# A change to a kernel

A Trainium2 kernel in raw Bass. Each change is traced through the code before it is run; then its result is given, and at the end why.

## The inputs

From the reference program:

~~~python
kernel_name = 'mk_adj_ffn_d2_adj_r2_1663c5'
~~~

The reference program's inputs, by name, type and shape:

~~~text
x: float32 [128, 64, 128]
adj: int32 [64, 64]
L0_gnn_w_qkv: float32 [128, 384]
L0_gnn_ln1_g: float32 [128]
L0_gnn_ln1_b: float32 [128]
L0_gnn_ln2_g: float32 [128]
L0_gnn_ln2_b: float32 [128]
L0_gnn_w1: float32 [128, 128]
L0_gnn_b1: float32 [128]
L0_gnn_w2: float32 [128, 128]
L0_gnn_b2: float32 [128]
L0_ffn_ln1_w: float32 [128]
L0_ffn_ln2_w: float32 [128]
L0_ffn_wq: float32 [128, 128]
L0_ffn_wk: float32 [64, 128]
L0_ffn_wv: float32 [64, 128]
L0_ffn_wo: float32 [128, 128]
L0_ffn_router_w: float32 [8, 128]
L0_ffn_w1: float32 [8, 341, 128]
L0_ffn_w2: float32 [8, 128, 341]
L0_ffn_w3: float32 [8, 341, 128]
L1_gnn_W1: float32 [128, 128]
L1_gnn_W2: float32 [128, 128]
L1_gnn_W3: float32 [128, 128]
L1_ffn_Wg: float32 [128, 8]
L1_ffn_bg: float32 [8]
L1_ffn_W1: float32 [8, 128, 512]
L1_ffn_b1: float32 [8, 512]
L1_ffn_W2: float32 [8, 512, 128]
L1_ffn_b2: float32 [8, 128]
~~~

## The kernel

This version passes the check below. Parts that the changes do not touch are left out, as marked.

~~~python
from collections import namedtuple
from contextlib import ExitStack
import concourse.bass as bass
from concourse import mybir
F32 = mybir.dt.float32
BF16 = mybir.dt.bfloat16
I32 = mybir.dt.int32
ALU = mybir.AluOpType
ACT = mybir.ActivationFunctionType
AX = mybir.AxisListType
FRAMES, NODES, C = 128, 64, 128
PAIRS = FRAMES // 2
PG = 4
GROUPS = PAIRS // PG
GT = PG * 128
PB = 2 * PG
EPS_LN = 1e-5
# ... lines 18 to 20 left out
NE = 8
HID1 = 341
HID2 = 512
TILE = 256
CAP = PAIRS * 128 + TILE
HALF = TILE // 2
FULL = 2 * PAIRS * 128 // TILE - 1
TILES = FULL + (2 * PAIRS * 128 + NE * (HALF - 1)) // HALF - 2 * FULL
UN = 4
# ... lines 30 to 36 stand in the diff
LISTS = 2 * (NE + 1)
FULL_K = PAIRS * 128 // TILE - 1
TILES_K = FULL_K + (PAIRS * 128 + NE * (HALF - 1)) // HALF - 2 * FULL_K
# ... lines 40 to 43 left out
class Signal:
    def __init__(self, sem, per):
        self.sem, self.per = sem, per
    def now(self, g, j=0):
        return self.sem, (g + 3) * self.per + (j + 1)
    def before(self, g, j=None, turns=1):
        return self.sem, (g + 3 - turns) * self.per + (self.per if j is None else j + 1)
def take_semaphore(ctx, nc, name):
    sem = ctx.enter_context(nc.semaphore(name))
    TAKEN.append(sem)
    return sem
# ... lines 55 to 66 left out
def open_signals(eng, signals):
    for s in signals:
        eng.sem_inc(s.sem, 3 * s.per)
# ... lines 70 to 74 left out
def skewed(eng, step, first=2, ahead=2):
# ... lines 76 to 89 left out
def runs_batch(t):
    return not isinstance(t, int) or 0 <= t < GROUPS // 2
def row_bcast(vec, rows=128):
    n = vec.shape[-1]
    return bass.AP(vec.tensor, vec.offset, [[0, rows], [1, n]])
def build(nc, A, out):
    TAKEN.clear()
    with ExitStack() as ctx:
        def sb(name, shape, dt=F32):
            return ctx.enter_context(nc.sbuf_tensor(name, shape, dt))
# ... lines 100 to 111 left out
        nobody = sb("nobody", [128, TRASH // 128, ROW])
# ... lines 113 to 123 left out
        fill_sem = ctx.enter_context(nc.semaphore("fill_sem"))
        later_sem = ctx.enter_context(nc.semaphore("later_sem"))
        nobody_sem = ctx.enter_context(nc.semaphore("nobody_sem"))
        psum = ctx.enter_context(nc.psum_tensor("psum", [128, 8, 512], F32))
        banks = [psum[:, i, :] for i in range(8)]
        x_dram = A["x"].rearrange("(t f) n c -> (f n) t c", f=2)
        out_dram = out[0:FRAMES].rearrange("(t f) n c -> (f n) t c", f=2)
        out_rows = out.rearrange("f n c -> (f n) c")
        list1 = nc.dram_tensor("dispatch1", ((NE + 1) * CAP, ROW), F32, kind="Internal").ap()
        list2 = nc.dram_tensor("dispatch2", (LISTS * CAP, ROW), F32, kind="Internal").ap()
        shapes = dict(wqkv=[128, 2 * C], wo=[128, 128], wr=[128, NE], lnw=[128, 1], ln2w=[128, 1], rope=[128, 2, D1],
                      kvsel=[128, KV1],
                      causal32=[128, NODES], w1=[128, C], w2=[128, C], w3=[128, C], wg=[128, NE], bg=[128, NE])
        W = {n: sb("W_" + n, shape) for n, shape in shapes.items()}
        def behind(sp):
            for i in range(1, 4):
                n = PAIRS // 4
                sp.dma_start(x[:, n * i:n * i + n, :], x_dram[:, n * i:n * i + n, :]).then_inc(x_sem, 16)
            for tile, src in [(rev[:, :], A["c_rev"]), (ids[:, :], A["c_ids"]), (tri32[:, :], A["c_tri"]),
                              (trash[:, :], A["c_trash"]), (le[:, :, :], A["c_le"]), (iota[:, :, :].rearrange("t a i -> t (a i)"), row_bcast(A["c_iota"]))]:
                sp.dma_start(tile, src).then_inc(const_sem, 16)
            sp.dma_start(iota2[:, :, :].rearrange("t a i -> t (a i)"), row_bcast(A["c_iota2"])).then_inc(later_sem, 16)
            sp.dma_start(starts[:, :, :].rearrange("t k e -> t (k e)"), row_bcast(A["c_starts"])).then_inc(later_sem, 16)
            loads = [(W["wqkv"][:, :], A["c_wqkv"]), (W["kvsel"][:, :], A["c_kvsel"]), (W["wo"][:, :], A["c_wo"]),
# ... lines 148 to 150 left out
                     (W["w3"][:, :], A["L1_gnn_W3"]), (W["wg"][:, :], A["L1_ffn_Wg"]), (W["bg"][:, :], row_bcast(A["L1_ffn_bg"]))]
            for tile, src in loads:
                sp.dma_start(tile, src).then_inc(later_sem, 16)
            sp.wait_ge(nobody_sem, 2)
            for rows, spare in ((list1, NE), (list2, NE), (list2, 2 * NE + 1)):
                tiles = rows.rearrange("(a t p) c -> a p t c", t=2, p=128)
                for i in range(SPARE):
                    n = 2 * (NE + i)
                    sp.dma_start(tiles[spare * CAP // TILE + i], nobody[:, n:n + 2, :]).then_inc(fill_sem, 16)
            sp.wait_ge(fill_sem, 16 * 3 * SPARE)
        early = dict(x_dram=x_dram, first=first_sem, proj=proj_sem, x0=x0_sem, x1=x1_sem, x=x_sem, ffn=ffn_sem, const=const_sem,
# ... lines 162 to 168 stand in the diff
        with ExitStack() as attention_ctx:
            sizes = dict(s=1024, pt=1024, v0=1088, v1=1088, y=GT, yT=GT, sq=GT, fT=GT)
            common = {n: attention_ctx.enter_context(nc.sbuf_tensor("common_" + n, [128, size], F32)) for n, size in sizes.items()}
            attention = attention_parts(attention_ctx, nc, W, x, vn, psum, banks, c, T, state, list1, early, (later_sem, 16 * 15), common, ahead, A["c_wall1"])
            phase_gnn0(nc, A, x, c, banks, behind, early, attention, common)
# ... lines 174 to 180 stand in the diff
        dve.wait_ge(*w)
    dve.sem_inc(gate.sem, 1)
    for p in range(PG):
        dve.bn_stats(st[:, p, :], src(p)).then_inc(bn.sem, 1)
    dve.wait_ge(*bn.now(g, PG - 1))
    dve.sem_inc(gate.sem, 1)
# ... lines 187 to 190 left out
def phase_gnn0(nc, A, x, c, banks, behind, early, attention, common):
    ident, identb, half, maskb, adj, nobody = (c[n] for n in "ident identb half maskb adj nobody".split())
    with ExitStack() as ctx:
        def sb(name, shape, dt=F32):
            return ctx.enter_context(nc.sbuf_tensor("g0_" + name, shape, dt))
        def sig(name, per=1):
            return Signal(take_semaphore(ctx, nc, "g0_" + name), per)
        wqkv = sb("wqkv", [128, 3 * C])
        hsel = sb("hsel", [128, H0 // 2])
        w1 = sb("w1", [128, C])
# ... lines 201 to 213 left out
        vs = [common[n][:, :].rearrange("m (f hp h2 d) -> m f hp h2 d", f=2 * PG, hp=4, h2=2) for n in ("v0", "v1")]
# ... lines 215 to 227 left out
        gate = sig("gate")
# ... lines 229 to 240 left out
        dve_signals = [bn0, ag0, ve0_ready, bn1, ag1, ve1_ready, bn2, ag2, ve2_ready, off_ready, mx_ready,
                       s_ready, rc_ready, o_ready, t_ready, n1_ready, u_ready, n2_ready]
        xn_ready = sig("xn_ready", PG)
        xT_ready, q_ready, k_ready = sig("xT_ready"), sig("q_ready", 4), sig("k_ready", 4)
        v_ready, e_ready, pt_ready = sig("v_ready", 2), sig("e_ready", PG), sig("pt_ready", PG)
# ... lines 246 to 775 left out
class Routing:
    def __init__(self, ctx, nc, name, consts, state):
        def sb(n, shape, dt=F32):
            return ctx.enter_context(nc.sbuf_tensor(f"{name}_{n}", shape, dt))
        def sig(n, per=1):
            return Signal(take_semaphore(ctx, nc, f"{name}_{n}"), per)
        self.c, self.state = consts, state
        self.lg = sb("lg", [128, PB, NE])
        self.eq = sb("eq", [128, PB, NE])
        self.m = sb("m", [128, 2, PB])
# ... lines 786 to 793 stand in the diff
        self.pos = [sb(f"pos{i}", [128, 2, PB], I32) for i in range(2)]
# ... lines 795 to 808 stand in the diff
        self.pool_signals = [self.tagged]
    def tensor_logits(self, pe, bank, flatT, wr, half):
        lo = NE * PG * half
        for p in range(PG):
            i = pe.matmul(bank[:, lo + NE * p:lo + NE * p + NE], flatT[:, 128 * p:128 * p + 128], wr[:, :],
                          start=(p == 0 and half == 0), stop=True, skip_group_check=True)
        i.then_inc(self.pe_logits.sem, 1)
    def tensor_rank(self, pe, t, bank):
        pe.wait_ge(*self.both_ready.now(t))
# ... lines 818 to 821 left out
        for q in range(PB):
            m = self.both[:, q, :]
            i = pe.matmul(r[:, NE * (q + 1):NE * (PB + 1)], self.c["ones"][:, :],
# ... lines 825 to 831 stand in the diff
        rev = bass.AP(c["rev"], 0, [c["rev"][:, :].ap[0], [0, PB], [1, NE]])
        s = self.step
        dve.wait_ge(*self.pe_logits.now(2 * t + 1))
        bv = bank[:, 0:NE * PB].rearrange("t (p e) -> t p e", p=PB)
        if self.state.get("bias") is not None:
# ... lines 837 to 841 left out
        src = self.lg[:, :, :]
        n = 1
        for k in range(2):
# ... lines 845 to 859 left out
            if k == 0:
                dve.wait_ge(*s.now(t, n - 1))
                dve.scalar_tensor_tensor(out=self.eq[:, :, :].rearrange("t p e -> t (p e)"),
                                         in0=self.oh[:, 0, :, :].rearrange("t p e -> t (p e)"), scalar=-1e30,
                                         in1=self.lg[:, :, :].rearrange("t p e -> t (p e)"),
                                         op0=ALU.mult, op1=ALU.add).then_inc(s.sem, 1)
                n += 1
                src = self.eq[:, :, :]
        dve.wait_ge(*s.now(t, n - 1))
# ... lines 869 to 905 stand in the diff
        dve.wait_ge(*self.pe_rank.now(t))
        dve.wait_ge(*s.before(t))
        b = base[:, :]
        dve.tensor_tensor(self.rows[:, :, :], bank[:, 64:64 + NE * (PB + 1)].rearrange("t (p e) -> t p e", e=NE),
                          bass.AP(b.tensor, b.offset, [b.ap[0], [0, PB + 1], [1, NE]]), ALU.add).then_inc(s.sem, 1)
        dve.wait_ge(*s.now(t, 0))
        dve.tensor_copy(base[:, :], self.rows[:, PB, :]).then_inc(s.sem, 1)
# ... lines 913 to 927 left out
    def pool_tag(self, pool, t, flat):
        pool.wait_ge(*self.tagged.before(t, turns=2))
        pool.wait_ge(*self.step.now(t, 4))
        pool.sem_inc(self.gate.sem, 1)
        pool.tensor_copy(flat[:, :, C], self.c["ids"][:, bass.ds(t * PB, PB)]).then_inc(self.tagged.sem, 1)
        pool.tensor_copy(flat[:, :, C + 1], self.key[:, 0, :]).then_inc(self.tagged.sem, 1)
# ... lines 934 to 939 stand in the diff
            at = 2 * PB * t + n
            if at >= OUT:
                pool.wait_ge(self.landed[at % OUT], self.sent(at - OUT, at % OUT))
            pool.indirect_dma_start(out=dest, out_offset=bass.IndirectOffsetOnAxis(ap=self.pos[t % 2][:, k, p:p + 1], axis=0),
                                    in_=flat[:, p, :], in_offset=None).then_inc(self.landed[at % OUT], 16)
# ... lines 945 to 947 left out
class Tables:
    links = 28
    lists = NE + 1
    def __init__(self, ctx, nc):
        def sb(n, shape, dt=F32):
            return ctx.enter_context(nc.sbuf_tensor("tab_" + n, shape, dt))
        self.tail = sb("tail", [128, NE], I32)
        self.cneg = sb("cneg", [128, NE])
        self.ti, self.tj = sb("ti", [128, NE], I32), sb("tj", [128, NE], I32)
        self.tf, self.th = sb("tf", [128, NE]), sb("th", [128, NE])
        self.first, self.own = sb("first", [128, NE + 1]), sb("own", [128, NE + 1])
        self.step = sb("step", [128, 2, NE])
        self.left, self.cumleft = sb("left", [128, NE]), sb("cumleft", [128, NE])
        self.cm, self.cum = sb("cm", [128, NE, NE]), sb("cum", [128, NE])
        self.ge, self.go = sb("ge", [128, TILES, NE]), sb("go", [128, TILES, NE])
        self.ei, self.off = sb("ei", [128, TILES]), sb("off", [128, TILES])
        self.rv = sb("rv", [128, TILES])
        self.table = sb("table", [128, 2, TILES], I32)
    def signals(self, ctx, nc, name):
        self.chain, self.filled = [take_semaphore(ctx, nc, f"{name}_{n}") for n in ("chain", "filled")]
    def vector(self, dve, c, base, counted):
# ... lines 969 to 971 left out
        th, first, own, step, left, cumleft = self.th, self.first, self.own, self.step, self.left, self.cumleft
        ge, go, ei, off, rv, table = self.ge, self.go, self.ei, self.off, self.rv, self.table
        HPE = CAP // HALF
# ... lines 975 to 1005 left out
        for kind, lo, hi, ends in kinds:
            then(dve.tensor_tensor(ge[:, lo:hi, :], each_expert(iota[:, 0, lo:hi], hi - lo), each_tile(ends[:, :], hi - lo), ALU.is_ge))
        then(dve.tensor_reduce(ei[:, :], ge[:, :, :], AX.X, ALU.add))
        for kind, lo, hi, ends in kinds:
# ... lines 1010 to 1017 left out
        nobody = c["nobody"]
# ... lines 1019 to 1025 left out
    def __init__(self, ctx, nc, name, consts, base, bias):
        def sb(n, shape, dt=F32):
            return ctx.enter_context(nc.sbuf_tensor(f"{name}_{n}", shape, dt))
        def sig(n, per=1):
            return Signal(take_semaphore(ctx, nc, f"{name}_{n}"), per)
        self.c, self.base, self.bias = consts, base, bias
        self.lg = sb("lg", [128, PB, NE])
        self.eq = sb("eq", [128, PB, NE])
        self.m = sb("m", [128, 2, PB])
        self.key = sb("key", [128, 2, PB])
        self.oh = sb("oh", [128, 2, PB, NE], BF16)
        self.d = sb("d", [128, 2, PB])
        self.rows = sb("rows", [128, 2, PB + 1, NE])
        self.pick = sb("pick", [128, 2, PB, NE])
        self.posf = sb("posf", [128, 2, PB])
        self.pos = [sb(f"pos{i}", [128, 2, PB], I32) for i in range(2)]
        self.step = sig("step", 12)
        self.d_ready = sig("d_ready")
        self.e_ready = sig("e_ready")
        self.pstep = sig("pstep", 5)
        self.pe_logits = sig("pe_logits")
        self.pe_rank = sig("pe_rank")
        self.gate = sig("gate")
        self.landed = [take_semaphore(ctx, nc, f"{name}_landed{i}") for i in range(OUT)]
        self.tagged = sig("tagged")
        self.dve_signals = [self.step, self.d_ready, self.pstep]
        self.act_signals = [self.e_ready]
        self.pe_signals = [self.pe_logits, self.pe_rank]
        self.pool_signals = [self.tagged]
    def tensor_logits(self, pe, bank, flatT, wr, half):
        lo = NE * PG * half
# ... lines 1057 to 1074 left out
        def over_e(ap):
            return bass.AP(ap.tensor, ap.offset, [ap.ap[0], [1, PB], [0, NE]])
# ... lines 1077 to 1082 left out
        src = self.lg[:, :, :]
# ... lines 1084 to 1109 left out
    def scalar_exp(self, act, t, flat):
        act.wait_ge(*self.d_ready.now(t))
        act.activation(flat[:, :, C + 1], self.d[:, t % 2, :], ACT.Exp).then_inc(self.e_ready.sem, 1)
# ... lines 1113 to 1151 left out
class SplitTables:
    links = 28
    lists = LISTS
    def __init__(self, ctx, nc):
        def sb(n, shape, dt=F32):
            return ctx.enter_context(nc.sbuf_tensor("stab_" + n, shape, dt))
        self.base = sb("base", [128, 2, NE])
        self.tail = sb("tail", [128, 2, NE], I32)
        self.cneg = sb("cneg", [128, 2, NE])
        self.ti, self.tj = sb("ti", [128, 2, NE], I32), sb("tj", [128, 2, NE], I32)
        self.tf, self.th = sb("tf", [128, 2, NE]), sb("th", [128, 2, NE])
        self.first, self.own = sb("first", [128, 2, NE + 1]), sb("own", [128, 2, NE + 1])
        self.step = sb("step", [128, 2, 2, NE])
        self.left, self.cumleft = sb("left", [128, 2, NE]), sb("cumleft", [128, 2, NE])
        self.cm, self.cum = sb("cm", [128, 2, NE, NE]), sb("cum", [128, 2, NE])
        self.ge, self.go = sb("ge", [128, 2, TILES_K, NE]), sb("go", [128, 2, TILES_K, NE])
        self.ei, self.off = sb("ei", [128, 2, TILES_K]), sb("off", [128, 2, TILES_K])
        self.table = sb("table", [128, 2, 2 * TILES_K], I32)
    def signals(self, ctx, nc, name):
        self.chain, self.filled = [take_semaphore(ctx, nc, f"{name}_{n}") for n in ("chain", "filled")]
    def vector(self, dve, c, counted):
        dve.wait_ge(*counted)
        le, iota, starts, base = c["le"], c["iota2"], c["starts"], self.base
        tail, cneg, ti, tj, tf, cm, cum = self.tail, self.cneg, self.ti, self.tj, self.tf, self.cm, self.cum
        th, first, own, step, left, cumleft = self.th, self.first, self.own, self.step, self.left, self.cumleft
# ... lines 1177 to 1208 left out
        for kind, lo, hi, ends in kinds:
# ... lines 1210 to 1213 left out
        for kind, lo, hi, ends in kinds:
# ... lines 1215 to 1218 left out
        at, ex = [table[:, i, :].rearrange("t (k n) -> t k n", k=2) for i in range(2)]
        then(dve.tensor_tensor(at, off[:, :, :], iota[:, 1:3, :], ALU.add))
        then(dve.tensor_scalar(ex, ei[:, :, :], float(NE - 1), None, ALU.min))
    def sync(self, sp, c, rows_in):
        nobody = c["nobody"]
        sp.wait_ge(self.chain, 1)
        for k in range(2):
            for e in range(NE):
                row = sp.value_load(self.tail[0:1, k, e:e + 1], min_val=0, max_val=(LISTS - 1) * CAP)
                sp.dma_start(rows_in[bass.ds(row, TILE), :].rearrange("(t p) c -> p t c", t=2), nobody[:, 2 * e:2 * e + 2, :])\
                  .then_inc(self.filled, 16)
        sp.wait_ge(self.filled, 16 * 2 * NE)
class Ahead:
    def __init__(self, ctx, nc, name, width):
        self.w = ctx.enter_context(nc.sbuf_tensor(f"{name}_w", [128, width], F32))
        self.xg = ctx.enter_context(nc.sbuf_tensor(f"{name}_xg", [128, 2, ROW], F32))
        self.probe = ctx.enter_context(nc.sbuf_tensor(f"{name}_probe", [128, 1], F32))
        self.loaded = {n: ctx.enter_context(nc.semaphore(f"{name}_{n}_loaded")) for n in ("m1", "m2")}
    def sync(self, sp, name, T, R, wall, rows_in):
        sp.wait_ge(T.chain, T.links)
        at = sp.value_load(T.table[0:1, 0, 0:1], min_val=0, max_val=T.lists * (CAP // HALF) - 2)
        ex = sp.value_load(T.table[0:1, 1, 0:1], min_val=0, max_val=NE - 1)
        sp.dma_start(self.w[:, 0:wall.shape[-1]], wall[bass.ds(ex, 1), :, :].rearrange("a p n -> p (a n)")).then_inc(self.loaded[name], 16)
        for t in range(GROUPS // 2 - 2, GROUPS // 2):
            R.wait_landed(sp, t)
        sp.dma_start(self.xg[:, :, :], rows_in.rearrange("(a p) c -> a p c", p=HALF)[bass.ds(at, 2), :, :].rearrange("a p c -> p a c"))\
          .then_inc(self.loaded[name], 16)
Parts = namedtuple("Parts", "prepare_pool prepare_dve open_pool open_dve open_act open_pe tensor scalar scalar_end vector "
                   "vector_end gpsimd gpsimd_end sync hT_ready")
def attention_parts(ctx, nc, W, x, vn, psum, banks, c, T, state, dest, early, later, common, ahead, wall):
    ident, identb, half = c["ident"], c["identb"], c["half"]
    def sb(name, shape, dt=F32):
        return ctx.enter_context(nc.sbuf_tensor("a1_" + name, shape, dt))
    def sig(name, per=1):
        return Signal(take_semaphore(ctx, nc, "a1_" + name), per)
    FR = 2 * PG
    REP = H1 // KV1
    HQK = 2 * H1 + 2 * KV1
# ... lines 1257 to 1269 left out
    vs = [sb(f"v{i}", [128, FR, KV1, D1 + 1]) for i in range(2)]
# ... lines 1271 to 1277 left out
    flat = [common[n][:, 0:PB * ROW].rearrange("n (p c) -> n p c", p=PB) for n in ("v0", "v1")]
    fT = common["fT"]
    gate, act_gate = sig("gate"), sig("act_gate")
    setup = take_semaphore(ctx, nc, "a1_setup")
    R = Routing(ctx, nc, "a1r", c, state)
# ... lines 1283 to 1287 left out
    rc_ready, y_ready = sig("rc_ready"), sig("y_ready", 4)
    x2_ready, ms_ready = sig("x2_ready"), sig("ms_ready")
    dve_signals = [bn, part, vs_ready, inv_ready, in_ready, vn_ready, turned, r_ready, mx_ready, s_ready,
                   rc_ready, y_ready, x2_ready, ms_ready] + R.dve_signals
    hT_ready, v_ready, e_ready, pt_ready = sig("hT_ready"), sig("v_ready", 4), sig("e_ready", 2), sig("pt_ready", 2)
    q_ready, k_ready = sig("q_ready", 2), sig("k_ready", 2)
    yT_ready, fT_ready = sig("yT_ready"), sig("fT_ready")
    h_ready, sq_ready, flat_ready = sig("h_ready", PG), sig("sq_ready", PG), sig("flat_ready", PG)
    act_signals = [hT_ready, v_ready, e_ready, pt_ready, q_ready, k_ready, yT_ready, fT_ready,
                   h_ready, sq_ready, flat_ready] + R.act_signals
    root_ready = sig("root_ready")
# ... lines 1299 to 1303 left out
    bT, bP0, bP1, bR, bS0, bS1, bO0, bO1 = banks
# ... lines 1305 to 1326 left out
        dve.tensor_scalar(state["base"][:, :], c["rev"][:, :], -float(CAP), float(NE * CAP), ALU.mult, ALU.add).then_inc(made, 1)
# ... lines 1328 to 1476 left out
    def scalar(act, tail):
# ... lines 1478 to 1547 left out
        def out_flat(i, t, b):
# ... lines 1549 to 1553 left out
            for p in range(PG):
                act.activation(flat[b // 2][:, PG * (b % 2) + p, 0:C], vt(i, p), ACT.Copy, scale=root[:, 2, p:p + 1]).then_inc(flat_ready.sem, 1)
# ... lines 1556 to 1560 left out
            act.activation(fT[:, :], bT[:, :], ACT.Copy, scale=ln2w[:, 0:1]).then_inc(fT_ready.sem, 1)
        def step(g, b, h):
# ... lines 1563 to 1568 stand in the diff
            exp(g, 1)
            if g == 0:
# ... lines 1571 to 1581 left out
    def vector(dve, x_ready, tail):
# ... lines 1583 to 1621 left out
                def halves(t):
                    u = t[:, a, 2 * H1 * n:, :]
                    return bass.AP(u.tensor, u.offset, [u.ap[0], [64, 2], [0 if n else 128, 2], [1, 64]])
# ... lines 1625 to 1669 left out
        def step(g, b, h):
# ... lines 1671 to 1675 left out
            soft(g, 1)
            if g == 0:
# ... lines 1678 to 1683 stand in the diff
            rotated(g + 1, 0)
# ... lines 1685 to 1691 stand in the diff
            norm(g)
            if g == 0:
# ... lines 1694 to 1696 left out
    def gpsimd(pool):
        def roots(g):
            if not runs_root(g):
                return
            lo, hi = (0 if runs(g + 2) else 2), (3 if runs(g - 2) else 2)
# ... lines 1702 to 1708 left out
            pool.tensor_tensor(root[:, lo:hi, :], pin[:, lo:hi, :], cube[:, lo:hi, :], ALU.pow).then_inc(root_ready.sem, 1)
        def step(g, b, h):
            roots(g)
            if b % 2 == 0 and runs_batch(h - 2):
                R.pool_tag(pool, h - 2, flat[h % 2])
                R.pool_scatter(pool, h - 2, 0, 6, flat[h % 2], dest)
            if b % 2 == 1 and runs_batch(h - 2):
# ... lines 1716 to 1726 stand in the diff
        T.sync(sp, c, dest)
        ahead.sync(sp, "m1", T, R, wall, dest)
    return Parts(prepare_pool, prepare_dve, open_pool, open_dve, open_act, open_pe, tensor, scalar, scalar_end, vector,
                 vector_end, gpsimd, gpsimd_end, sync, hT_ready)
def phase_experts(nc, banks, c, T, state, rows_in, rows_out, wall, name, x, late, scale, ahead):
    chunks, HID = CH1, HID1
    NK = len(chunks)
# ... lines 1734 to 1736 left out
    with ExitStack() as ctx:
        def sb(n, shape, dt=F32):
            return ctx.enter_context(nc.sbuf_tensor(f"{name}_{n}", shape, dt))
        def sig(n, per=UN):
            return Signal(take_semaphore(ctx, nc, f"{name}_{n}"), per)
        def raw(n):
            return take_semaphore(ctx, nc, f"{name}_{n}")
        w = [ahead.w] + [sb(f"w{i}", [128, NW]) for i in range(1, UN)]
        xg = [ahead.xg] + [sb(f"xg{i}", [128, 2, ROW]) for i in range(1, UN)]
        yb = [sb(f"yb{i}", [128, 2, C]) for i in range(UN)]
        xT = [sb(f"xT{i}", [128, TILE]) for i in range(2)]
# ... lines 1748 to 1753 stand in the diff
        stored = [raw(f"stored{i}") for i in range(UN)]
        pe_x, pe_up, pe_down = sig("pe_x"), sig("pe_up", UN * NK), sig("pe_down")
        xT_ready, act_done = sig("xT_ready"), sig("act_done", UN * NK)
# ... lines 1757 to 1762 stand in the diff
        bT, bY = banks[0], banks[7]
        up_banks = [banks[1:1 + NK], banks[4:4 + NK]]
# ... lines 1765 to 1767 left out
        def halves(g, j):
            return 2 if not isinstance(g, int) or g * UN + j < FULL else 1
# ... lines 1770 to 1780 left out
        with nc.Block() as block:
# ... lines 1782 to 1862 left out
            def _(act):
# ... lines 1864 to 1869 left out
                def body(g, last=False):
                    n = tiles_in(g)
                    for j in range(n):
                        rows = HALF * halves(g, j)
                        for k, (c0, cn) in enumerate(chunks):
                            act.wait_ge(*pe_up.now(g, NK * j + k))
                            act.wait_ge(*h_ready.now(g, NK * (j - 2) + k))
# ... lines 1877 to 1881 left out
                turns(act, 0, LIKE, body)
                for g in range(LIKE, TURNS):
# ... lines 1884 to 1896 stand in the diff
                def body(g, first=False, adds=True):
                    for j in range(tiles_in(g)):
                        rows = HALF * halves(g, j)
                        if adds:
                            late_add(g, j)
                        for k, (c0, cn) in enumerate(chunks):
                            dve.wait_ge(*act_done.now(g, NK * j + k))
                            dve.wait_ge(*pe_down.now(g, j - 2))
                            dve.tensor_tensor(hT[j % 2][0:cn, k, 0:rows], up_banks[j % 2][k][0:cn, TILE:TILE + rows],
                                              sg[j % 2][0:cn, k, 0:rows], ALU.mult).then_inc(h_ready.sem, 1)
                        if not (first and j == 0):
# ... lines 1908 to 1913 stand in the diff
                        dve.wait_ge(stored[j], sent(g, j))
                    n = halves(g, j)
                    dve.tensor_scalar(dst[j][:, 0:n], xg[j][:, 0:n, C + 1], rv[:, bass.ds(g * UN + j, 1)], float(TOKENS),
                                      ALU.not_equal, ALU.mult).then_inc(dst_ready.sem, 1)
                    dve.wait_ge(*dst_ready.now(g, 3 * j))
# ... lines 1919 to 1924 stand in the diff
                        dve.wait_ge(stored[j % UN], sent(gg, j % UN))
                body(0, first=True)
                body(1)
                turns(dve, 2, LIKE, body)
                for g in range(LIKE, TURNS):
                    body(g, adds=g < PAIRS // UN)
                stored_before(TURNS - 1, LAST - 1)
# ... lines 1932 to 1943 stand in the diff
        for b in range(self.depth):
            g = turn * self.depth + b
            if not isinstance(turn, int) or turn > 0:
                eng.wait_ge(*self.mixed.before(g, turns=self.depth))
            eng.sem_inc(self.gate, 1)
# ... lines 1949 to 1964 stand in the diff
            return ctx.enter_context(nc.sbuf_tensor("g1_" + name, shape, dt))
        def sig(name, per=1):
            return Signal(take_semaphore(ctx, nc, "g1_" + name), per)
        w1, w2, w3, wg, bg = (W[n] for n in "w1 w2 w3 wg bg".split())
# ... lines 1969 to 1978 left out
        s = sb("s", [128, PG, NODES])
        pr = sb("pr", [128, PG, 2, NODES])
        pt = sb("pt", [128, PG, 128])
        rc = sb("rc", [128, PG])
        o = sb("o", [128, PG, C])
        flat = [sb(f"flat{i}", [128, PB, ROW]) for i in range(3)]
        fT = sb("fT", [128, GT])
# ... lines 1986 to 1992 stand in the diff
        e_steps = sig("e_steps", 3)
        rc_ready, o_ready, x3_ready = sig("rc_ready", 2), sig("o_ready", PG), sig("x3_ready")
        flat_ready = sig("flat_ready", PG)
        gate = sig("gate")
        dve_signals = bn + part + vs + [xn_ready, e_steps, rc_ready, x3_ready, flat_ready]\
# ... lines 1998 to 2001 left out
        root_ready = sig("root_ready")
# ... lines 2003 to 2005 left out
        bT, bH1, bH2, bH3, bE, bO0, bO1, bR = banks
# ... lines 2007 to 2027 left out
        with nc.Block() as block:
# ... lines 2029 to 2180 left out
            def _(dve):
                def head_x(i, b):
                    if runs(i):
                        M.vector_mix(dve, i, b, x)
                def head_stats(i):
# ... lines 2186 to 2192 stand in the diff
                    dve.wait_ge(*root_ready.now(i))
                    dve.wait_ge(*pe_xT.before(i))
                    for p in range(PG):
                        dve.tensor_scalar(xn[:, p, :], xt(i, p), mv[:, 0, p, 0:1], rs[:, 0, p:p + 1],
                                          ALU.subtract, ALU.mult).then_inc(xn_ready.sem, 1)
# ... lines 2198 to 2300 left out
def phase_last(nc, banks, c, T, rows_in, out_rows, wall, ahead):
    chunks, HID = CH2, HID2
    NK = len(chunks)
    NW = wall.shape[-1]
    ident = c["ident"]
    with ExitStack() as ctx:
        def sb(n, shape, dt=F32):
            return ctx.enter_context(nc.sbuf_tensor(f"m2_{n}", shape, dt))
        def sig(n, per=UN):
            return Signal(take_semaphore(ctx, nc, f"m2_{n}"), per)
        def raw(n):
            return take_semaphore(ctx, nc, f"m2_{n}")
        w = [ahead.w] + [sb(f"w{i}", [128, NW]) for i in range(1, UN)]
        xg = [ahead.xg] + [sb(f"xg{i}", [128, 2, ROW]) for i in range(1, UN)]
        yb = [sb(f"yb{i}", [128, 2, C]) for i in range(UN)]
        xT = [sb(f"xT{i}", [128, TILE]) for i in range(2)]
        hT = [sb(f"hT{i}", [128, NK, TILE]) for i in range(2)]
        total = [sb(f"total{i}", [128, 2]) for i in range(UN)]
        share = [sb(f"share{i}", [128, 2]) for i in range(UN)]
        dsti = [sb(f"dsti{i}", [128, 2], I32) for i in range(UN)]
        table = T.table
        loaded = [raw(f"loaded{i}") for i in range(UN)]
        stored = [raw(f"stored{i}") for i in range(UN)]
        pe_x, pe_up, pe_down = sig("pe_x"), sig("pe_up", UN * NK), sig("pe_down")
        xT_ready, h_ready = sig("xT_ready"), sig("h_ready", UN * NK)
        y_ready, yw_ready = sig("y_ready"), sig("yw_ready")
        share_ready = sig("share_ready", 4 * UN)
        gate, read_gate = raw("gate"), raw("read_gate")
        list_halves = rows_in.rearrange("(a p) c -> a p c", p=HALF)
# ... lines 2330 to 2336 left out
        def halves(g, j):
            return 2 if not isinstance(g, int) or g % SIDE * UN + j < FULL_K else 1
# ... lines 2339 to 2358 left out
        with nc.Block() as block:
            @block.sync
            def _(sp):
                def read(g, j):
                    if j == 0 and isinstance(g, int) and g == 0:
                        return
                    at = sp.value_load(table[0:1, 0, bass.ds(g * UN + j, 1)], min_val=0, max_val=LISTS * (CAP // HALF) - 2)
                    ex = sp.value_load(table[0:1, 1, bass.ds(g * UN + j, 1)], min_val=0, max_val=NE - 1)
                    sp.wait_ge(*yw_ready.now(g, j - UN))
                    sp.sem_inc(read_gate, 1)
                    sp.dma_start(w[j][:, 0:NW], wall[bass.ds(ex, 1), :, :].rearrange("a p n -> p (a n)")).then_inc(loaded[j], 16)
                    n = halves(g, j)
                    sp.dma_start(xg[j][:, 0:n, :], list_halves[bass.ds(at, n), :, :].rearrange("a p c -> p a c")).then_inc(loaded[j], 16)
                def body(g, k):
                    for j in range(UN):
                        read(g, j)
                all_turns(sp, body)
            @block.gpsimd
            def _(pool):
                def body(g, k):
                    for j in range(UN):
                        pool.wait_ge(*yw_ready.now(g, j))
                        pool.wait_ge(*share_ready.now(g, 4 * j + 3))
# ... lines 2382 to 2475 left out
                def row_share(g, k, j):
                    here(dve, g, j)
                    if not isinstance(g, int) or g > 0:
                        dve.wait_ge(stored[j], sent(g, j) if isinstance(g, int) else sent_in(k, g, j))
                    n = halves(g, j)
                    sr = share_ready
                    dve.tensor_scalar(total[j][:, 0:n], xg[j][:, 0:n, C + 1], 1.0, None, ALU.add).then_inc(sr.sem, 1)
                    dve.wait_ge(*sr.now(g, 4 * j))
                    dve.reciprocal(share[j][:, 0:n], total[j][:, 0:n]).then_inc(sr.sem, 1)
                    if k == 1:
                        dve.wait_ge(*sr.now(g, 4 * j + 1))
                        dve.tensor_tensor(share[j][:, 0:n], share[j][:, 0:n], xg[j][:, 0:n, C + 1], ALU.mult).then_inc(sr.sem, 1)
                    else:
                        dve.sem_inc(sr.sem, 1)
                    dve.tensor_copy(dsti[j][:, 0:n], xg[j][:, 0:n, C]).then_inc(sr.sem, 1)
# ... lines 2491 to 2538 left out
    w1, w2, w3 = (np.asarray(inputs[f"L0_ffn_w{i}"]).transpose(0, 2, 1) for i in (1, 2, 3))
    a["c_wall1"] = np.ascontiguousarray(np.concatenate([w1, w3, by_chunk(w2)], axis=2))
    w1, w2, b1, b2 = (np.asarray(inputs["L1_ffn_" + n]) for n in ("W1", "W2", "b1", "b2"))
# ... lines 2542 to 2552 left out
    A = {}
    for n, a in arrays.items():
        A[n] = nc.dram_tensor(f"in_{n}", a.shape, mb.dt.from_np(a.dtype), kind="ExternalInput").ap()
# ... lines 2556 to 2559 left out
~~~

## The check

Each version is built for the chip and then run in the instruction-level simulator with its race detector on. The run must end, and the outputs must be finite and agree with the reference within bounds. A version can fail by a data race, a semaphore race, a deadlock, NaN or inf, wrong values, a read of memory that it has not written, or a refusal by the build. The simulator fills memory that was never written with NaN and refuses most reads of bytes that still belong to an earlier tile. The race detector takes semaphore waits and drains, with what follows from them, as order. Queue order serves between TensorE's matmuls and transposes, except in the row-tile case below; on another engine it does not order a compute instruction's write after an earlier compute instruction's read, whatever the distance. It also counts as data races, when nothing orders them, two engines on one PSUM bank and 32-partition quadrant, reads included; two matmuls from different row tiles of one tiling mode into one bank and quadrant; and two Pool instructions in which different Q7 cores both read or both write the same 16 partitions, the cores being counted from each operand's start partition. A wait on an engine's compute instruction covers its earlier compute instructions. Most reads of SBUF or PSUM bytes last written under another tensor's name are refused, padding included.

## Change 1, to the kernel above

~~~diff
--- before.py
+++ after.py
@@ -30,7 +30,7 @@
 DEPTH = 8
 OUT = 3
 TOKENS = FRAMES * NODES
-ROW = C + 2
+ROW = C + 4
 SPARE_FULL = NE // 2 - 1
 SPARE = (2 * SPARE_FULL + TILES - FULL + 1) // 2
 TRASH = (NE + SPARE) * TILE
@@ -162,7 +162,7 @@
                      nobody=nobody_sem)
         c = dict(ident=ident, identb=identb, half=half, rev=rev, tri=tri, ones=ones, adj=adj, ids=ids, nobody=nobody,
                  le=le, iota=iota, tri32=tri32, maskb=maskb, trash=trash, starts=starts, iota2=iota2)
-        state = dict(base=sb("base1", [128, NE]), w=sb("w1", [128, 2, PAIRS]))
+        state = dict(base=sb("base1", [128, NE]))
         vn = sb("vn", [128, PAIRS, C])
         T = Tables(ctx, nc)
         ahead = Ahead(ctx, nc, "ahead", max(A[n].shape[-1] for n in ("c_wall1", "c_wall2")))
@@ -174,7 +174,7 @@
         rows1 = nc.dram_tensor("rows1", (2 * TOKENS + TRASH, C), F32, kind="Internal").ap()
         phase_experts(nc, banks, c, T, state, list1, rows1, A["c_wall1"], "m1", x, vn, W["ln2w"], ahead)
         T2 = SplitTables(ctx, nc)
-        phase_gnn1(nc, W, x, banks, c, T2, state, rows1, list2, ahead, A["c_wall2"], out_dram)
+        phase_gnn1(nc, W, x, banks, c, T2, rows1, list2, ahead, A["c_wall2"], out_dram)
         phase_last(nc, banks, c, T2, list2, out_rows, A["c_wall2"], ahead)
 def norm_stats(dve, src, st, mv, ve, bn, agg, vs, g, eps, gate, waits=()):
     for w in waits:
@@ -786,8 +786,7 @@
         self.key = sb("key", [128, 2, PB])
         self.oh = sb("oh", [128, 2, PB, NE])
         self.both = sb("both", [128, PB, NE], BF16)
-        self.d = sb("d", [128, PAIRS, NE + 1])
-        self.z = sb("z", [128, PAIRS])
+        self.d = sb("d", [128, 2, PB, NE + 1])
         self.rows = sb("rows", [128, PB + 1, NE])
         self.pick = sb("pick", [128, 2, PB, NE])
         self.posf = sb("posf", [128, 2, PB])
@@ -795,14 +794,14 @@
         self.step = sig("step", 12)
         self.both_ready = sig("both_ready")
         self.d_ready = sig("d_ready", 2)
-        self.e_ready = sig("e_ready")
-        self.wstep = sig("wstep", 5)
+        self.e_ready = sig("e_ready", 2)
+        self.z_ready = sig("z_ready")
         self.pstep = sig("pstep", 5)
         self.pe_logits = sig("pe_logits")
         self.pe_rank = sig("pe_rank")
         self.gate = sig("gate")
         self.landed = [take_semaphore(ctx, nc, f"{name}_landed{i}") for i in range(OUT)]
-        self.dve_signals = [self.step, self.both_ready, self.d_ready, self.wstep, self.pstep]
+        self.dve_signals = [self.step, self.both_ready, self.d_ready, self.z_ready, self.pstep]
         self.act_signals = [self.e_ready]
         self.pe_signals = [self.pe_logits, self.pe_rank]
         self.tagged = sig("tagged", 2)
@@ -825,7 +824,7 @@
                           bass.AP(m.tensor, m.offset, [m.ap[0], [0, PB - q], [1, NE]]),
                           start=False, stop=(q == PB - 1), skip_group_check=True)
         i.then_inc(self.pe_rank.sem, 1)
-    def vector_choose(self, dve, t, bank, with_z):
+    def vector_choose(self, dve, t, bank):
         c = self.c
         def over_e(ap):
             return bass.AP(ap.tensor, ap.offset, [ap.ap[0], [1, PB], [0, NE]])
@@ -869,37 +868,19 @@
         dve.wait_ge(*self.pe_rank.before(t))
         dve.tensor_tensor(self.both[:, :, :], self.oh[:, 0, :, :], self.oh[:, 1, :, :], ALU.add)\
            .then_inc(self.both_ready.sem, 1)
-        d = self.d[:, bass.ds(t * PB, PB), :]
+        dve.wait_ge(*self.z_ready.before(t, turns=2))
+        dve.wait_ge(*self.e_ready.before(t, turns=2))
+        d = self.d[:, t % 2, :, :]
         dve.tensor_tensor(d[:, :, NE], self.m[:, 1, :], self.m[:, 0, :], ALU.subtract).then_inc(self.d_ready.sem, 1)
-        if with_z:
-            dve.tensor_tensor(d[:, :, 0:NE], self.lg[:, :, :], over_e(self.m[:, 0, :]), ALU.subtract)\
-               .then_inc(self.d_ready.sem, 1)
-        else:
-            dve.sem_inc(self.d_ready.sem, 1)
-    def scalar_exp(self, act, with_z):
-        act.wait_ge(*self.d_ready.now(GROUPS // 2 - 1, 1))
-        lo = 0 if with_z else NE
-        act.activation(self.d[:, :, lo:NE + 1], self.d[:, :, lo:NE + 1], ACT.Exp).then_inc(self.e_ready.sem, 1)
-    def vector_weights(self, dve, with_z):
-        w = self.state["w"]
-        s = self.wstep
-        dve.wait_ge(*self.e_ready.now(0))
-        e2 = self.d[:, :, NE]
-        if with_z:
-            dve.tensor_reduce(self.z[:, :], self.d[:, :, 0:NE], AX.X, ALU.add).then_inc(s.sem, 1)
-            dve.wait_ge(*s.now(0, 0))
-            dve.scalar_tensor_tensor(out=self.z[:, :], in0=self.z[:, :], scalar=1e-9, in1=e2,
-                                     op0=ALU.mult, op1=ALU.add).then_inc(s.sem, 1)
-        else:
-            dve.sem_inc(s.sem, 1)
-            dve.tensor_copy(self.z[:, :], e2).then_inc(s.sem, 1)
-        dve.wait_ge(*s.now(0, 1))
-        dve.tensor_scalar(self.z[:, :], self.z[:, :], 1.0, None, ALU.add).then_inc(s.sem, 1)
-        dve.wait_ge(*s.now(0, 2))
-        dve.reciprocal(w[:, 0, :], self.z[:, :]).then_inc(s.sem, 1)
-        dve.wait_ge(*s.now(0, 3))
-        dve.tensor_tensor(w[:, 1, :], w[:, 0, :], e2, ALU.mult).then_inc(s.sem, 1)
-        dve.wait_ge(*s.now(0, 4))
+        dve.tensor_tensor(d[:, :, 0:NE], self.lg[:, :, :], over_e(self.m[:, 0, :]), ALU.subtract).then_inc(self.d_ready.sem, 1)
+    def scalar_exp(self, act, t, flat):
+        d = self.d[:, t % 2, :, :]
+        act.wait_ge(*self.d_ready.now(t, 1))
+        act.activation(flat[:, :, C + 2], d[:, :, NE], ACT.Exp).then_inc(self.e_ready.sem, 1)
+        act.activation(d[:, :, 0:NE], d[:, :, 0:NE], ACT.Exp).then_inc(self.e_ready.sem, 1)
+    def vector_z(self, dve, t, flat):
+        dve.wait_ge(*self.e_ready.now(t, 1))
+        dve.tensor_reduce(flat[:, :, C + 3], self.d[:, t % 2, :, 0:NE], AX.X, ALU.add).then_inc(self.z_ready.sem, 1)
     def vector_rows(self, dve, t, bank):
         base = self.state["base"]
         s = self.pstep
@@ -934,6 +915,7 @@
     def pool_scatter(self, pool, t, first, last, flat, dest):
         pool.wait_ge(*self.pstep.now(t, 4))
         pool.wait_ge(*self.tagged.now(t, 1))
+        pool.wait_ge(*self.z_ready.now(t))
         pool.sem_inc(self.gate.sem, 1)
         for n in range(first, last):
             p, k = n // 2, n % 2
@@ -1563,6 +1545,8 @@
             head_T(g + 1)
             out_T(g - 1)
             exp(g, 0)
+            if b % 2 == 0 and runs_batch(h - 2):
+                R.scalar_exp(act, h - 2, flat[h % 2])
             if g == 0:
                 tail(1)
             out_flat(g - 2, h - 1, (b - 2) % 4)
@@ -1678,6 +1662,7 @@
                 tail(2)
             if b % 2 == 0 and runs_batch(h - 2):
                 R.vector_rows(dve, h - 2, bR)
+                R.vector_z(dve, h - 2, flat[h % 2])
             head_vn(g + 2)
             rotate(g + 1, 0)
             rotate(g + 1, 1)
@@ -1685,7 +1670,7 @@
             rotated(g + 1, 1)
             out_x2(g - 1)
             if b % 2 == 1 and runs_batch(h - 1):
-                R.vector_choose(dve, h - 1, bR, True)
+                R.vector_choose(dve, h - 1, bR)
             if g == 0:
                 tail(3)
             head_stats(g + 3)
@@ -1716,11 +1701,9 @@
                 R.pool_scatter(pool, h - 2, 6, 16, flat[h % 2], dest)
         return step
     def scalar_end(act):
-        R.scalar_exp(act, True)
         act.activation(ahead.probe[:, :], ident[:, 0:1], ACT.Silu)
     def vector_end(dve):
         T.vector(dve, c, state["base"], R.pstep.now(GROUPS // 2 - 1, 4))
-        R.vector_weights(dve, True)
     def gpsimd_end(pool):
         R.pool_tail(pool)
     def sync(sp):
@@ -1748,6 +1731,8 @@
         sg = [sb(f"sg{i}", [128, NK, TILE]) for i in range(2)]
         hT = [sb(f"hT{i}", [128, NK, TILE]) for i in range(2)]
         dst = [sb(f"dst{i}", [128, 2]) for i in range(UN)]
+        total = [sb(f"total{i}", [128, 2]) for i in range(UN)]
+        share = [sb(f"share{i}", [128, 2]) for i in range(UN)]
         dsti = [sb(f"dsti{i}", [128, 2], I32) for i in range(UN)]
         rv, table = T.rv, T.table
         loaded = [raw(f"loaded{i}") for i in range(UN)]
@@ -1757,6 +1742,7 @@
         h_ready = sig("h_ready", UN * NK)
         y_ready = sig("y_ready")
         dst_ready = sig("dst_ready", 3 * UN)
+        share_ready = sig("share_ready", 6 * UN)
         gate, read_gate = raw("gate"), raw("read_gate")
         list_halves = rows_in.rearrange("(a p) c -> a p c", p=HALF)
         HPE = CAP // HALF
@@ -1884,13 +1870,16 @@
                     body(g, last=g == TURNS - 1)
             @block.vector
             def _(dve):
-                open_signals(dve, [y_ready, dst_ready, h_ready])
+                open_signals(dve, [y_ready, dst_ready, share_ready, h_ready])
                 def out(g, j):
                     jj = j % UN
                     dve.wait_ge(*pe_down.now(g, j))
                     n = halves(g, j)
                     src = bY[:, 0:n * C].rearrange("r (t c) -> r t c", t=n)
-                    dve.tensor_copy(yb[jj][:, 0:n, :], src).then_inc(y_ready.sem, 1)
+                    dve.wait_ge(*share_ready.now(g, 6 * j + 5))
+                    v = share[jj][:, 0:n]
+                    dve.tensor_tensor(yb[jj][:, 0:n, :], src, bass.AP(v.tensor, v.offset, [v.ap[0], [1, n], [0, C]]), ALU.mult)\
+                       .then_inc(y_ready.sem, 1)
                 def late_add(g, j):
                     xt = x[:, bass.ds(g * UN + j, 1), :]
                     dve.tensor_tensor(xt, xt, late[:, bass.ds(g * UN + j, 1), :], ALU.add)
@@ -1908,6 +1897,7 @@
                             stored_before(g, j - 1)
                             out(g, j - 1)
                         where(g, j)
+                        row_share(g, j)
                 def where(g, j):
                     here(dve, g, j)
                     if not isinstance(g, int) or g > 0:
@@ -1919,6 +1909,20 @@
                     dve.tensor_tensor(dst[j][:, 0:n], dst[j][:, 0:n], xg[j][:, 0:n, C], ALU.add).then_inc(dst_ready.sem, 1)
                     dve.wait_ge(*dst_ready.now(g, 3 * j + 1))
                     dve.tensor_copy(dsti[j][:, 0:n], dst[j][:, 0:n]).then_inc(dst_ready.sem, 1)
+                def row_share(g, j):
+                    n = halves(g, j)
+                    sr = share_ready
+                    row, sum_, out_ = xg[j][:, 0:n, :], total[j][:, 0:n], share[j][:, 0:n]
+                    dve.tensor_scalar(sum_, row[:, :, C + 3], 1e-9, 1.0, ALU.mult, ALU.add).then_inc(sr.sem, 1)
+                    dve.tensor_scalar(out_, row[:, :, C + 1], rv[:, bass.ds(g * UN + j, 1)], None, ALU.is_equal).then_inc(sr.sem, 1)
+                    dve.wait_ge(*sr.now(g, 6 * j))
+                    dve.tensor_tensor(sum_, sum_, row[:, :, C + 2], ALU.add).then_inc(sr.sem, 1)
+                    dve.wait_ge(*sr.now(g, 6 * j + 1))
+                    dve.tensor_tensor(out_, out_, row[:, :, C + 2], ALU.max).then_inc(sr.sem, 1)
+                    dve.wait_ge(*sr.now(g, 6 * j + 2))
+                    dve.reciprocal(sum_, sum_).then_inc(sr.sem, 1)
+                    dve.wait_ge(*sr.now(g, 6 * j + 4))
+                    dve.tensor_tensor(out_, out_, sum_, ALU.mult).then_inc(sr.sem, 1)
                 def stored_before(g, j):
                     gg = g - 1 if j < 0 else g
                     if not isinstance(gg, int) or gg > 0:
@@ -1932,12 +1936,12 @@
                 out(TURNS - 1, LAST - 1)
         clear_taken(nc)
 class Combine:
-    def __init__(self, ctx, nc, name, state, rows, depth=2):
-        self.state, self.depth = state, depth
+    def __init__(self, ctx, nc, name, rows, depth=2):
+        self.depth = depth
         self.rows = rows[0:2 * TOKENS, :].rearrange("(k t p) c -> p k t c", k=2, p=128)
         self.ys = [ctx.enter_context(nc.sbuf_tensor(f"{name}_y{i}", [128, 2, PG, C], F32)) for i in range(depth)]
         self.landed = [take_semaphore(ctx, nc, f"{name}_landed{i}") for i in range(depth)]
-        self.mixed = Signal(take_semaphore(ctx, nc, f"{name}_mixed"), 2 * PG)
+        self.mixed = Signal(take_semaphore(ctx, nc, f"{name}_mixed"), 2)
         self.gate = take_semaphore(ctx, nc, f"{name}_gate")
         self.dve_signals = [self.mixed]
     def fetch(self, eng, turn):
@@ -1949,16 +1953,13 @@
             for k in range(2):
                 eng.dma_start(self.ys[b][:, k, :, :], self.rows[:, k, bass.ds(g * PG, PG), :]).then_inc(self.landed[b], 16)
     def vector_mix(self, dve, g, b, x):
-        w = self.state["w"]
         dve.wait_ge(self.landed[b], (g - b) * (32 // self.depth) + 32)
+        xg = x[:, bass.ds(g * PG, PG), :]
         for k in range(2):
             if k:
-                dve.wait_ge(*self.mixed.now(g, PG - 1))
-            for p in range(PG):
-                xt = x[:, bass.ds(g * PG + p, 1), :].rearrange("p a c -> p (a c)")
-                dve.scalar_tensor_tensor(out=xt, in0=self.ys[b][:, k, p, :], scalar=w[:, k, bass.ds(g * PG + p, 1)], in1=xt,
-                                         op0=ALU.mult, op1=ALU.add).then_inc(self.mixed.sem, 1)
-def phase_gnn1(nc, W, x, banks, c, T, state1, rows1, dest, ahead, wall, out_dram):
+                dve.wait_ge(*self.mixed.now(g, 0))
+            dve.tensor_tensor(xg, xg, self.ys[b][:, k, :, :], ALU.add).then_inc(self.mixed.sem, 1)
+def phase_gnn1(nc, W, x, banks, c, T, rows1, dest, ahead, wall, out_dram):
     ident, identb, half, adj = c["ident"], c["identb"], c["half"], c["adj"]
     with ExitStack() as ctx:
         def sb(name, shape, dt=F32):
@@ -1986,7 +1987,7 @@
         setup = take_semaphore(ctx, nc, "g1_setup")
         R = SplitRouting(ctx, nc, "g1r", c, T.base, bg)
         T.signals(ctx, nc, "g1t")
-        M = Combine(ctx, nc, "g1c", state1, rows1)
+        M = Combine(ctx, nc, "g1c", rows1)
         x3_stored = take_semaphore(ctx, nc, "g1_x3_stored")
         bn, part, vs = [sig("bn0", PG), sig("bn1", PG)], [sig("part0", PG), sig("part1", PG)], [sig("vs0"), sig("vs1")]
         xn_ready, h3_ready = sig("xn_ready", PG), sig("h3_ready")
@@ -2186,7 +2187,7 @@
                     if not runs(i):
                         return
                     norm_stats(dve, lambda p: xt(i, p), st[:, 0, :, :], mv[:, 0, :, :], ve[:, 0, :], bn[0], part[0],
-                               vs[0], i, EPS_LN, gate, [M.mixed.now(i, 2 * PG - 1), root_ready.before(i)])
+                               vs[0], i, EPS_LN, gate, [M.mixed.now(i, 1), root_ready.before(i)])
                 def head_xn(i):
                     if not runs(i):
                         return
~~~

### Trace

1. Hunks in order.
- `ROW` goes from 130 to 132: `nobody`, `list1`, `list2`, both `flat` sets, `xg`, `ahead.xg`.
- `state["w"]` is removed, and `phase_gnn1` loses `state`.
- Routing: `d` becomes [128, 2, PB, NE+1], `z` goes; `e_ready` per 2; `wstep` replaced by `z_ready`.
- `vector_choose` writes `d[t%2]` behind two new waits; `scalar_exp` writes `flat[..., C+2]`; `vector_z` writes `flat[..., C+3]`; `vector_weights` is removed.
- `pool_scatter` gains a wait on `z_ready.now(t)`.
- ACT step calls `scalar_exp`, DVE step calls `vector_z`; the end calls are dropped.
- `phase_experts`: `total`, `share`, `share_ready` (6·UN), `row_share`; `out` multiplies `bY` by `share`.
- `Combine`: `mixed` per 2, plain adds; `head_stats` waits on `mixed.now(i, 1)`.

2. Shapes. Attention `flat` views `common` "v0"/"v1" columns `0:PB * ROW` = 8·132 = 1056, under 1088. SBUF growth is at most a few hundred bytes per buffer, less the removed `w`, `z` and the larger `d`. Closed.

3. Routing semaphores. `z_ready` opens at 3. `before(t, turns=2)` = t+2, met for t=0,1 by the opening; t=2 needs 4, which is `vector_z(0)`. `e_ready.before(t, turns=2)` = 2t+4: t=0 gives 4, t=1 gives 6, both within the opening 6; t=7 needs 18 = 6+2·6, the second exp of batch 5. So the rewrite of `d[t%2]` follows the exp and the reduce of batch t-2. `scalar_exp` waits `d_ready.now(t, 1)`, and `vector_z` waits `e_ready.now(t, 1)`, which covers both activations.

4. Deadlock? `vector_choose(t)` runs in the odd step of h = t+1; `scalar_exp(t)` and `vector_z(t)` run in the next, even step (h = t+2). DVE waits in `vector_z` for ACT, which before it runs `head_T(g + 1)`, `out_T(g - 1)`, `exp(g, 0)`. Those need `head_vn(g+1)` and `out_x2`-side work of the previous step, and `soft(g, 0)`, which by the order of `soft(g, 1)` precedes `vector_z`. Their bodies are left out; no cycle shows in the printed lines.

5. Write after read on attention `flat[h%2]`. Columns C+2 and C+3 of batch t overwrite what the scatter of batch t-2 read. `out_flat` wrote columns 0:C of the same buffer for batch t earlier on ACT, and its waits are left out. `scalar_exp` waits on `d_ready`, which follows `pe_logits`, computed from that flat content, so it sits downstream of `out_flat(t)`. The scatter waits on `z_ready.now(t)`, which covers the exp write through `vector_z`. Reuse for batch t+2 is ordered by the landed waits that guard columns 0:C. No race is shown.

6. `share_ready` counts. `row_share` makes 6 increments per tile. Op3 waits index 0, op4 index 1, the reciprocal index 2, the last multiply index 4, which covers op4 (index 3). `out(g, j)` waits `6*j+5`; for `out(g, -1)` the value is (g+3)·24 + 0, the last increment of turn g-1, with `jj` = 3. Counts agree.

7. Write after read on `total[j]` and `share[j]`. `share[j]` was last read by `out(g-1, j)`. Before `row_share(g, j)`, `where` waits `stored[j]`, whose scatter follows `y_ready` from that `out`. `where` also waits on `dst_ready.now(g, 3j+1)`, a later DVE instruction that covers all earlier ones. Closed for both buffers.

8. Reload of `xg[j]` against the new reads. `row_share(g, j)` reads `xg[j]` after the three `dst_ready` increments. The SP waits in `phase_experts` are left out. A wait on `y_ready` of tile j would cover the reads, since `out(g, j)` follows `row_share`. A wait on `dst_ready` alone would not. A wait on `pe_down` of tile j does not clearly cover them either, since `h_ready` of tile j precedes `row_share`. This remains a possible race on unseen lines.

9. The new `out` has one PSUM input and one SBUF input with a stride-0 broadcast, which is legal. Its access to `bY` replaces the copy under the same `pe_down` wait.

10. Values. The weight is max(is_equal(key0, rv), e2)/(1+e2+1e-9·z). `where` sends `key0 != rv` rows to slot 1. First choice gives 1/total because e2 ≤ 1; second choice gives e2/total. This matches the removed `vector_weights`. `Combine` adds both halves; `fetch` waits `mixed.before(turns=depth)` with per 2, which is consistent.

11. Filler rows. `row_share` reads columns C+2 and C+3 of `xg` rows that came from `nobody`. The fill of `nobody` is left out and unchanged; SP waits `nobody_sem` ≥ 2, for two writers. If one is a memset over the whole tile, zeros give total = 1 and a finite share. If it names columns, the new ones stay unwritten. This is not decided by printed lines.

12. Second phase `flat`: `sb(f"flat{i}", [128, PB, ROW])` in `phase_gnn1` now has 132 columns. The diff does not touch `SplitRouting`. Its `scalar_exp` writes `flat[:, :, C + 1]`, `tagged` has per 1 (one write, the id column C that `phase_last` reads), and 0:C holds the features. Previously these covered all 130 columns. No hunk adds a write to C+2 or C+3 of these tiles. `phase_last` loads `xg[j][:, 0:n, :]` full width from `list2`, whose rows are ROW wide, so the scatter into `dest` = `list2` moves `flat[:, p, :]` as the printed `Routing` scatter does.

13. What do those two columns hold? The "g1_flat" tiles are allocated after the attention and expert contexts are freed, so their bytes were last written under other names. The check refuses most reads of bytes last written under another tensor's name, padding included. A whole-tile memset of these tiles in the setup would close this; it had no purpose when all 130 columns were written each batch, and none is printed. The attention `flat` escapes because it writes all 132 columns under the `common` names. The values never reach the output, since `phase_last` uses only columns 0 to C+1, so the failure would be the refused read at the first scatter of `phase_gnn1`.

14. Weighing. Counts and values hold in steps 3, 6 and 10. The race in step 8 and the filler columns in step 11 depend on unseen lines and are only possible; the second would fall in the same class of unwritten read. The widened gnn1 `flat` with two columns that no printed line writes is met on every schedule. The forecast is a refused read of stale bytes in the scatter to `list2`.

Verdict before the run: it reads memory that it has not written, or goes out of bounds (chance of passing: 27 in 100).

### Result

The version read memory that it had not written, or went out of bounds.

~~~text
RuntimeError: Attempt to read data for sbuf tensor g1_flat0 (id: 203) accessed memory that's potentially conflicting with
  - m1_hT0 (line 1722, 
~~~

## Trying a fix

Steps 12 to 14 found it. `g1_flat0` (id 203) is the widened `flat` of `phase_gnn1`. Line 1722, the `return` of `sb` in `phase_experts`, belongs to the older owner `m1_hT0`; the message is cut there. `SplitRouting.scalar_exp` can write both missing columns before its counted activation.

~~~diff
--- before.py
+++ after.py
@@ -1092,4 +1092,6 @@
     def scalar_exp(self, act, t, flat):
         act.wait_ge(*self.d_ready.now(t))
+        for n in range(C + 2, ROW):
+            act.activation(flat[:, :, n], self.d[:, t % 2, :], ACT.Exp)
         act.activation(flat[:, :, C + 1], self.d[:, t % 2, :], ACT.Exp).then_inc(self.e_ready.sem, 1)
     def vector_rows(self, dve, t, bank):
~~~

Every batch now writes columns C+2 and C+3 of its own `flat`, behind the same waits as C+1. `e_ready` keeps its count, and a wait on it covers the earlier activations. No space is added, and `phase_last` ignores the values. What remains is anything later that the refusal hid; a pass is more likely than not. Chance of passing: 77 in 100.

The patched version passed the check.

The pass confirms that columns C+2 and C+3 now have a writer ahead of the read; it does not prove the chip, where the patched version was not run. The patch cures the fault at the cost of two extra activations per batch, whose values the printed lines never use. That the scatter waits on `e_ready` lies on left-out lines. Setting these columns once in the setup of `phase_gnn1` would likely also do; that was not run.

## Why change 1 failed

The deciding rule is the check's own: most reads of bytes last written under another tensor's name are refused, padding included. Before the change the row ended at column C+1, which the printed `scalar_exp` of `SplitRouting` writes, and that version passed, so no column that the scatter read lacked a writer.

On a chip (not run), stale bytes would travel into `list2` and `xg`. The printed lines of `phase_last` read only columns C and C+1 there, so likely only the checker objects.

The trace in hindsight. Steps 12 and 13 decided it. Step 12 inferred the `SplitRouting` scatter and id write from left-out lines. Step 13 assumed no whole-tile memset in the setup, and the refusal bears that out. Steps 4, 5, 8 and 11 rested on left-out waits or the left-out fill of `nobody`. The patched version touches neither the `xg[j]` reload in `phase_experts` nor that fill, and it passes, so the doubts of steps 8 and 11 close, in the simulator only.

To carry over. When a change widens a row constant, list every tile and DRAM list sized by it, including those used by code the diff does not touch. Check that each new column has a writer under that tile's name before anything reads it.
